# A change to a kernel

A Trainium2 kernel in raw Bass for eight cores. Each change is traced through the code before it is run; then its result is given, and at the end why.

## The inputs

From the reference program:

~~~python
kernel_name = 'mk_adaln_d1_jaxref_2048_d534ad'
def setup_inputs(seed: int = 0):
    np.random.seed(seed)
    _w = jnp.asarray
    def _L0_attn_setup():
        import jax, jax.numpy as jnp
        import numpy as np
        B, S, DIM = (2, 2048, 2048)
        NUM_HEADS, HEAD_DIM, KV_PER = (16, 128, 1)
        NUM_KV = NUM_HEADS * KV_PER
        QKV_OUT = (NUM_HEADS + 2 * NUM_KV) * HEAD_DIM
        key = jax.random.key(seed)
        k1, k2, k3 = jax.random.split(key, 3)
        x = jax.random.normal(k1, (B, S, DIM), dtype=jnp.float32)
        w_qkv = jax.random.normal(k2, (DIM, QKV_OUT), dtype=jnp.float32) * DIM ** (-0.5)
        w_out = jax.random.normal(k3, (NUM_HEADS * HEAD_DIM, DIM), dtype=jnp.float32) * (NUM_HEADS * HEAD_DIM) ** (-0.5)
        return {'x': x, 'w_qkv': w_qkv, 'w_out': w_out}
    _L0_attn_in = _L0_attn_setup()
    def _L0_ffn_setup():
        import jax, jax.numpy as jnp
        import numpy as np
        BLOCK_SIZE = 128
        TOP_K = 16
        key = jax.random.key(seed)
        ks = jax.random.split(key, 6)
        B, S, D = (4, 2048, 2048)
        I, R, NB = (8192, 128, 64)
        s = lambda k, shape, fan_in: jax.random.normal(k, shape, jnp.float32) * (1.0 / np.sqrt(fan_in))
        return {'x': jax.random.normal(ks[0], (B, S, D), jnp.float32), 'gate_w': s(ks[1], (I, D), D), 'up_w': s(ks[2], (I, D), D), 'down_w': s(ks[3], (D, I), I), 'router_w1': s(ks[4], (R, D), D), 'router_w2': s(ks[5], (NB, R), R)}
    _L0_ffn_in = _L0_ffn_setup()
    _L0_c = _w((lambda *s: np.random.randn(*s).astype(np.float32) * 0.05)(8, 2048))
    _L0_wmod = _w((lambda *s: np.random.randn(*s).astype(np.float32) * 0.05)(2048, 6 * 2048) * (2048 ** -0.5))
    _d = {
        "L0_attn_x": _L0_attn_in["x"],
        "L0_attn_w_qkv": _L0_attn_in["w_qkv"],
        "L0_attn_w_out": _L0_attn_in["w_out"],
        "L0_ffn_gate_w": _L0_ffn_in["gate_w"],
        "L0_ffn_up_w": _L0_ffn_in["up_w"],
        "L0_ffn_down_w": _L0_ffn_in["down_w"],
        "L0_ffn_router_w1": _L0_ffn_in["router_w1"],
        "L0_ffn_router_w2": _L0_ffn_in["router_w2"],
        "L0_c": _L0_c,
        "L0_wmod": _L0_wmod,
    }
    _x0 = _d["L0_attn_x"]
    _d["L0_attn_x"] = jax.random.normal(jax.random.fold_in(jax.random.key(seed), 1), (8, 2048, 2048), dtype=_x0.dtype)
    del _x0
    return _d
~~~

## The kernel

This version passes the check below.

~~~python
import numpy as np
import concourse.bass as bass
import concourse.mybir as mybir
from concourse.bass_utils import run_bass_kernel_spmd
F32 = mybir.dt.float32
BF16 = mybir.dt.bfloat16
AF = mybir.ActivationFunctionType
OP = mybir.AluOpType
AX = mybir.AxisListType.X
S, D, NT, NDC, H, I, NB = 2048, 2048, 16, 16, 16, 8192, 64
EXP_BIAS = -12.0
QK_SCALE = 1.0 / 128.0 ** 0.5
NSLOT = H * 32
GRP = 8
NGRP = NB // GRP
class Chain:
    def __init__(self, e, sem):
        self.e, self.sem, self.n = e, sem, 0
    def step(self, ins):
        ins.then_inc(self.sem, 1)
        self.n += 1
    def last(self):
        if self.n:
            self.e.wait_ge(self.sem, self.n)
class Fills:
    def __init__(self):
        self.v, self.q, self.k, self.tr = {}, {}, {}, {}
        self.n = 0
        for s in range(4):
            for t in range(4):
                self.v[0, 4 * s + t] = self.take()
            self.q[0, s] = self.take()
            self.k[0, s] = self.take()
        for s in range(NSLOT):
            if self.has_tr(s):
                self.tr[self.tr_of(s)] = self.take()
            if s % 2 == 0:
                f = self.at(s)
                if f:
                    kind, a, b = f
                    {"v": self.v, "q": self.q, "k": self.k}[kind][a, b] = self.take()
        self.tr[63] = self.take()
    def take(self):
        self.n += 1
        return self.n - 1
    @staticmethod
    def has_tr(s):
        return s % 8 == 2 and s >= 10
    @staticmethod
    def tr_of(s):
        return (s - 10) // 8
    @staticmethod
    def at(s):
        h, r = divmod(s, 32)
        j = r // 2
        if h < 14:
            if j % 2 == 1:
                return "v", h // 2 + 1, (h % 2) * 8 + j // 2
            j //= 2
        elif h == 15 or j >= 8:
            return None
        return ("q" if j < 4 else "k"), h + 1, j % 4
    @staticmethod
    def piece(s):
        k = {0: 0, 2: 1, 3: 2, 4: 3, 6: 4}.get(s % 8)
        return None if k is None or 5 * (s // 8) + k >= 256 else 5 * (s // 8) + k
    def w_last(self, w):
        return (self.q if w % 2 == 0 else self.k)[w // 2, 3]
FILL = Fills()
def ffn_round(r):
    first = ((0, 0), (0, 1), (0, 2), (1, 0), (1, 1), (1, 2), (0, 3), (1, 3))
    return first[r] if r < 8 else divmod(r, 4)
BLOCK_END = {}
for _r in range(4 * NB):
    BLOCK_END[ffn_round(_r)[0]] = _r
def build_nc():
    nc = bass.Bass("TRN2", target_bir_lowering=False)
    x_hbm = nc.dram_tensor("x", [S, D], F32, kind="ExternalInput").ap()
    c_h = nc.dram_tensor("c", [1, D], F32, kind="ExternalInput").ap()
    wmod_h = nc.dram_tensor("wmod", [6 * D, D], F32, kind="ExternalInput").ap()
    wqk_h = nc.dram_tensor("wqk", [H * 2 * 128, D], F32, kind="ExternalInput").ap()
    wv_h = nc.dram_tensor("wv", [8 * 128, 2 * D], F32, kind="ExternalInput").ap()
    wout_h = nc.dram_tensor("w_out", [4 * 128, 8192], F32, kind="ExternalInput").ap()
    wgu_h = nc.dram_tensor("wgu", [I, 2 * D], F32, kind="ExternalInput").ap()
    wd_h = nc.dram_tensor("wd", [I, D], F32, kind="ExternalInput").ap()
    r1_h = nc.dram_tensor("r1T", [128, D], F32, kind="ExternalInput").ap()
    r2_h = nc.dram_tensor("r2T", [128, NB], F32, kind="ExternalInput").ap()
    y_hbm = nc.dram_tensor("y", [S, D], F32, kind="ExternalOutput").ap()
    acc_h = nc.dram_tensor("acc", [S, D], F32, kind="Internal").ap()
    vec_h = nc.dram_tensor("vec", [2, D], F32, kind="Internal").ap()
    maskT_h = nc.dram_tensor("maskT", [NB, S], BF16, kind="Internal").ap()
    def alloc(name, shape, dt):
        return nc.alloc_sbuf_tensor(name, shape, dt).ap()
    ident = alloc("ident", [128, 128], BF16)
    identf = alloc("identf", [128, 128], F32)
    r2T = alloc("r2T_sb", [128, NB], F32)
    modv = alloc("modv", [128, 96], F32)
    parts = alloc("parts", [128, 256], F32)
    ca1 = alloc("ca1", [128, 16], F32)
    cb1 = alloc("cb1", [128, 16], F32)
    gcol = alloc("gcol", [128, 32], F32)
    gtmp = alloc("gtmp", [128, 32], F32)
    bnst = alloc("bnst", [128, 24], F32)
    mv = alloc("mv", [128, 32], F32)
    lnt = alloc("lnt", [128, 8], F32)
    rstd = alloc("rstd", [128, 16], F32)
    nmr = alloc("nmr", [128, 16], F32)
    inv4 = alloc("inv4", [128, 8], F32)
    m8 = alloc("m8", [128, 8], F32)
    R1 = alloc("R1", [128, 32768], BF16)
    R2 = alloc("R2", [128, 32768], BF16)
    M = alloc("M", [128, 37952], BF16)
    PS = nc.alloc_psum_tensor("PS", [128, 4096], F32).ap()
    def bank(i):
        return PS[:, 512 * i:512 * (i + 1)]
    def bankb(i):
        return bank(i).bitcast(BF16)
    def mb(byte, n):
        return M[:, byte // 2:byte // 2 + n]
    def mf(byte, n):
        return M[:, byte // 2:byte // 2 + 2 * n].bitcast(F32)
    hT = R1.rearrange("p (c t) -> p c t", c=16)
    combT = R2.rearrange("p (c t) -> p c t", c=16)
    h2T = combT
    x_a = [R2[:, 4096 * j:4096 * (j + 1)].bitcast(F32) for j in range(8)]
    pt = [mb(2048 * j, 1024) for j in range(2)]
    qT = [mb(4096 + 8192 * j, 2048) for j in range(2)]
    kT = [mb(8192 + 8192 * j, 2048) for j in range(2)]
    vv = [mb(20480 + 8256 * j, 4128).rearrange("p (t h j) -> p t h j", t=16, h=2) for j in range(2)]
    cst = [mb(36992 + 1024 * j, 512) for j in range(2)]
    wqk = [mb(39040 + 4096 * j, 2048).rearrange("p (c j) -> p c j", c=16) for j in range(3)]
    wv = [mb(51328 + 8192 * j, 4096).rearrange("p (c j) -> p c j", c=16) for j in range(2)]
    wm = [mb(67712 + 1024 * j, 512) for j in range(4)]
    silu_rep = mb(71808, 2048)
    wm_p = [mb(4096 + 4096 * j, 2048) for j in range(8)]
    c_rep = x_a[7]
    xs = [mf(b, 2048) for b in (51328, 59520, 4096, 20480, 12288)]
    ga_rep = mf(39040, 2048)
    lo = [mb(47232 + 1024 * j, 512) for j in range(4)]
    f32b = [mf(2048 * j, 512) for j in range(2)]
    r1f = xs[1]
    r1hi = mb(67712, 2048).rearrange("p (c j) -> p c j", c=16)
    r1lo = mb(71808, 2048).rearrange("p (c j) -> p c j", c=16)
    rr = mf(32832, 512)
    lg = mf(34880, 256)
    lz = mf(35904, 64)
    lz2 = mf(36160, 64)
    mask_tm = mb(36416, 256)
    mask_fm = mb(36928, 512)[0:64, :]
    wo = [R1[:, 8192 * j:8192 * (j + 1)].rearrange("p (c j) -> p c j", c=16) for j in range(4)]
    gu = [R1[:, 4096 * j:4096 * (j + 1)].rearrange("p (a c j) -> p a c j", a=2, c=16) for j in range(3)]
    hid = R1[:, 16384:32768].rearrange("p (b t) -> p b t", b=GRP)
    mrep = [mb(39040 + 1024 * j, 512) for j in range(8)]
    sil = [mb(28736 + 1024 * j, 512) for j in range(2)]
    um = [mb(30784 + 1024 * j, 512) for j in range(2)]
    wd = [mb(b + 4096 * j, 2048) for b in (4096, 51328) for j in range(4)]
    ys = [mf(20480, 2048), R1[:, 12288:16384].bitcast(F32), mf(67712, 2048)]
    gb_rep = [mf(0, 1024), mf(47232, 1024)]
    def sem(name):
        return nc.alloc_semaphore(name)
    s_gi, s_mk4 = sem("gp_init"), sem("mask_part")
    s_con, s_one, s_c, s_r2 = sem("con"), sem("ones"), sem("c_in"), sem("r2_in")
    s_dv = sem("dve_step")
    s_silu = sem("silu_c")
    s_wmp = [sem(f"wmp_in{j}") for j in range(8)]
    s_wm = [sem(f"wm_in{j}") for j in range(4)]
    s_mod, s_ca1, s_stt = sem("mod"), sem("ca1"), sem("mod_piece")
    s_xa = [sem(f"x_in{j}") for j in range(8)]
    s_var, s_rt, s_ln, s_xh = sem("ln_var"), sem("ln_root"), sem("ln_stat"), sem("xhat")
    s_t, s_ta, s_td = sem("x_tr"), sem("x_ev_act"), sem("x_ev_dve")
    s_wqk = [sem(f"wqk_in{j}") for j in range(3)]
    s_wv = [sem(f"wv_in{j}") for j in range(2)]
    s_u, s_ue = sem("fill_mm"), sem("fill_ev")
    s_s, s_exp, s_pv, s_cst = sem("s_mm"), sem("exp"), sem("pv_mm"), sem("norm")
    s_gc, s_vec, s_ga, s_gb = sem("gate_cols"), sem("vec_out"), sem("ga_in"), sem("gb_in")
    s_cb1 = sem("cb1")
    s_wo = [sem(f"wo_in{j}") for j in range(4)]
    s_r1, s_r1s = sem("r1_in"), sem("r1_split")
    s_op, s_x1 = sem("op_mm"), sem("x1")
    s_xs = [sem(f"xs_in{j}") for j in range(5)]
    s_xo = [sem(f"x1_out{j}") for j in range(5)]
    s_var2, s_rt2, s_ln2, s_xh2 = sem("ln2_var"), sem("ln2_root"), sem("ln2_stat"), sem("xhat2")
    s_t2, s_f, s_hi, s_lo = sem("h2_tr"), sem("h2_f32"), sem("h2_hi"), sem("h2_lo")
    s_z, s_rr, s_lg, s_mk = sem("rz_mm"), sem("rr"), sem("lg_mm"), sem("mask")
    s_mt, s_mf, s_mo = sem("mask_tr"), sem("mask_fm"), sem("mask_out")
    s_mr = [sem(f"mrep_in{j}") for j in range(8)]
    s_gu = [sem(f"gu_in{j}") for j in range(3)]
    s_wd = [sem(f"wd_in{j}") for j in range(8)]
    s_g, s_up, s_si, s_um, s_hid = sem("g_mm"), sem("u_mm"), sem("silu"), sem("um"), sem("hid")
    s_dn, s_y = sem("dn_mm"), sem("y_add")
    s_yi = [sem(f"y_in{j}") for j in range(3)]
    s_yo = [sem(f"y_out{j}") for j in range(3)]
    def pe_fill(e, u, kind, a, b, first, last):
        dst = bank(6 + u % 2)
        if first == 0:
            if u >= 2:
                e.wait_ge(s_ue, u - 1)
            if kind == "v":
                e.wait_ge(s_wv[a % 2], 16 * (a // 2 + 1))
            else:
                w = 2 * a + (kind == "k")
                e.wait_ge(s_wqk[w % 3], 16 * (w // 3 + 1))
        for dc in range(first, last):
            if kind == "v":
                mm = e.matmul(dst[:, 0:256], hT[:, dc, b * 128:(b + 1) * 128], wv[a % 2][:, dc, :],
                              start=(dc == 0), stop=(dc == 15))
            else:
                w = 2 * a + (kind == "k")
                mm = e.matmul(dst, wqk[w % 3][:, dc, :], hT[:, dc, b * 512:(b + 1) * 512],
                              start=(dc == 0), stop=(dc == 15))
        if last == 16:
            mm.then_inc(s_u, 1)
    def pe_head_tr(e, qi):
        u = FILL.tr[qi]
        e.wait_ge(s_ue, u - 1)
        e.wait_ge(s_cst, qi + 1)
        for st in range(4):
            mm = e.matmul(bankb(6 + u % 2)[:, st * 128:(st + 1) * 128],
                          cst[qi % 2][:, st * 128:(st + 1) * 128], ident,
                          start=(st == 0), stop=(st == 3), is_transpose=True)
        mm.then_inc(s_u, 1)
    def pe_x_tr(e, t, strip, dc):
        if t >= 4:
            e.wait_ge(s_ta if t % 2 == 0 else s_td, (t - 4) // 2 + 1)
        for k in range(4):
            i = 4 * strip + k
            if dc == 0:
                e.wait_ge(s_xh, i + 1)
            mm = e.matmul(bank(t % 4)[:, k * 128:(k + 1) * 128], x_a[i % 8][:, dc * 128:(dc + 1) * 128],
                          identf, start=(k == 0), stop=(k == 3), is_transpose=True)
        mm.then_inc(s_t, 1)
    def pe_scores(e, s):
        h, r = divmod(s, 32)
        q, g = divmod(r, 8)
        if s >= 2:
            e.wait_ge(s_exp, s - 1)
        if r == 0:
            e.wait_ge(s_ue, FILL.q[h, 3] + 1)
        if q == 0 and g % 2 == 0:
            e.wait_ge(s_ue, FILL.k[h, g // 2] + 1)
        for k in range(2):
            t = 2 * g + k
            mm = e.matmul(bank(2 * (s % 2) + k), kT[h % 2][:, t * 128:(t + 1) * 128],
                          qT[h % 2][:, q * 512:(q + 1) * 512], start=True, stop=True)
        mm.then_inc(s_s, 1)
    def pe_values(e, s):
        h, r = divmod(s, 32)
        q, g = divmod(r, 8)
        if h % 2 == 0 and q == 0:
            e.wait_ge(s_ue, FILL.v[h // 2, 2 * g + 1] + 1)
        if g == 0 and s:
            e.wait_ge(s_cst, s // 8)
        e.wait_ge(s_exp, s + 1)
        for k in range(2):
            for st in range(4):
                mm = e.matmul(bank(4 + st // 2)[:, (st % 2) * 129:(st % 2) * 129 + 129],
                              pt[s % 2][:, k * 512 + st * 128:k * 512 + (st + 1) * 128],
                              vv[(h // 2) % 2][:, 2 * g + k, h % 2, :],
                              start=(g == 0 and k == 0 and st % 2 == 0), stop=(g == 7 and k == 1),
                              skip_group_check=True)
        mm.then_inc(s_pv, 1)
    def pe_h2_tr(e, s, dc):
        t = 16 * s + dc
        if t >= 2:
            e.wait_ge(s_hi, t - 1)
        else:
            e.wait_ge(s_cst, 64)
        for k in range(4):
            i = 4 * s + k
            if dc == 0:
                e.wait_ge(s_xh2, i + 1)
            mm = e.matmul(bank(4 + t % 2)[:, k * 128:(k + 1) * 128], xs[i % 5][:, dc * 128:(dc + 1) * 128],
                          identf, start=(k == 0), stop=(k == 3), is_transpose=True)
        mm.then_inc(s_t2, 1)
        if dc >= 2:
            pe_router(e, s, dc - 2)
        if dc == 15:
            pe_router(e, s, 14)
            pe_router(e, s, 15)
    def pe_router(e, s, dc):
        t = 16 * s + dc
        if dc == 0:
            if s == 0:
                e.wait_ge(s_r1s, 8)
                e.wait_ge(s_ue, FILL.n)
            else:
                e.wait_ge(s_mf, s)
        e.wait_ge(s_hi, t + 1)
        hi_v = h2T[:, dc, s * 512:(s + 1) * 512]
        e.matmul(bank(6), r1hi[:, dc, :], hi_v, start=(dc == 0), stop=False)
        e.matmul(bank(6), r1lo[:, dc, :], hi_v, start=False, stop=False)
        e.wait_ge(s_lo, t + 1)
        e.matmul(bank(6), r1hi[:, dc, :], lo[t % 4], start=False, stop=(dc == 15)).then_inc(s_z, 1)
    def pe_logits(e, s):
        e.wait_ge(s_rr, s + 1)
        if s == 0:
            e.wait_ge(s_r2, 16)
            e.wait_ge(s_ue, FILL.n)
        else:
            e.wait_ge(s_mk, s)
        for tt in range(4):
            mm = e.matmul(bank(7)[:, tt * 64:(tt + 1) * 64], rr[:, tt * 128:(tt + 1) * 128], r2T,
                          start=True, stop=True, skip_group_check=True)
        mm.then_inc(s_lg, 1)
    def pe_mask_tr(e, s):
        e.wait_ge(s_mk, s + 1)
        for tt in range(4):
            mm = e.matmul(bankb(6)[0:64, tt * 128:(tt + 1) * 128], mask_tm[:, tt * 64:(tt + 1) * 64], ident,
                          start=(tt == 0), stop=(tt == 3), is_transpose=True)
        mm.then_inc(s_mt, 1)
    def pe(e):
        e.wait_ge(s_con, 4)
        t = 0
        for dc in range(NDC):
            for strip in range(2):
                pe_x_tr(e, t, strip, dc)
                t += 1
        u = 0
        for strip in range(4):
            if strip >= 2:
                for dc in range(NDC):
                    pe_x_tr(e, t, strip, dc)
                    t += 1
            done = (32, 32, 48, 64)[strip]
            e.wait_ge(s_ta, done // 2)
            e.wait_ge(s_td, done // 2)
            for k in range(4):
                pe_fill(e, u + k, "v", 0, 4 * strip + k, 0, 16)
            pe_fill(e, u + 4, "q", 0, strip, 0, 16)
            pe_fill(e, u + 5, "k", 0, strip, 0, 16)
            u += 6
        e.wait_ge(s_one, 2)
        pe_scores(e, 0)
        for s in range(NSLOT):
            if s + 1 < NSLOT:
                pe_scores(e, s + 1)
            if FILL.has_tr(s):
                pe_head_tr(e, FILL.tr_of(s))
            f = FILL.at(s - s % 2)
            if f:
                kind, a, b = f
                tile = {"v": FILL.v, "q": FILL.q, "k": FILL.k}[kind][a, b]
                pe_fill(e, tile, kind, a, b, 8 * (s % 2), 8 * (s % 2) + 8)
            pe_values(e, s)
        for i in range(NT):
            for n in range(4):
                k = 4 * i + n
                if k >= 4:
                    e.wait_ge(s_x1, k - 3)
                else:
                    e.wait_ge(s_exp, NSLOT)
                    e.wait_ge(s_wo[n], 16)
                if i % 4 == 0 and n == 0:
                    e.wait_ge(s_ue, FILL.tr[60 + i // 4] + 1)
                for c in range(16):
                    mm = e.matmul(bank(k % 4), combT[:, c, i * 128:(i + 1) * 128], wo[n][:, c, :],
                                  start=(c == 0), stop=(c == 15))
                mm.then_inc(s_op, 1)
                if k == 0:
                    pe_head_tr(e, 63)
                if i >= 4:
                    s = (i - 4) // 4
                    if i % 4 == 0 and n >= 2:
                        for dc in range(8 * n - 16, 8 * n - 8):
                            pe_h2_tr(e, s, dc)
                    if i % 4 == 1 and n == 0:
                        pe_logits(e, s)
                    if i % 4 == 1 and n == 3:
                        pe_mask_tr(e, s)
        for G in range(NGRP):
            for r in range(32 * G, 32 * G + 32):
                b, strip = ffn_round(r)
                if r < 2:
                    e.wait_ge(s_x1, 61 + 2 * r)
                else:
                    e.wait_ge(s_si, r - 1)
                e.wait_ge(s_gu[b % 3], 16 * (b // 3 + 1))
                e.wait_ge(s_hi, 16 * (strip + 1))
                for dc in range(16):
                    mm = e.matmul(bank(2 * (r % 2)), gu[b % 3][:, 0, dc, :],
                                  h2T[:, dc, strip * 512:(strip + 1) * 512],
                                  start=(dc == 0), stop=(dc == 15))
                mm.then_inc(s_g, 1)
                if r < 2:
                    e.wait_ge(s_x1, 62 + 2 * r)
                else:
                    e.wait_ge(s_um, r - 1)
                for dc in range(16):
                    mm = e.matmul(bank(2 * (r % 2) + 1), gu[b % 3][:, 1, dc, :],
                                  h2T[:, dc, strip * 512:(strip + 1) * 512],
                                  start=(dc == 0), stop=(dc == 15))
                mm.then_inc(s_up, 1)
                if 1 <= r <= 4:
                    for dc in range(4 * r - 4, 4 * r):
                        pe_h2_tr(e, 3, dc)
                if r == 5:
                    pe_logits(e, 3)
                if r == 6:
                    pe_mask_tr(e, 3)
            if G == 0:
                e.wait_ge(s_mf, 4)
            for i in range(NT):
                for n in range(4):
                    k = G * 64 + 4 * i + n
                    if k >= 4:
                        e.wait_ge(s_y, k - 3)
                    if i % 4 == 0 and n == 0:
                        e.wait_ge(s_hid, 32 * G + 29 + i // 4)
                    for b in range(GRP):
                        if i == 0 and n == 0:
                            e.wait_ge(s_wd[b], 16 * (G + 1))
                        mm = e.matmul(bank(4 + k % 4), hid[:, b, i * 128:(i + 1) * 128],
                                      wd[b][:, n * 512:(n + 1) * 512], start=(b == 0), stop=(b == GRP - 1))
                    mm.then_inc(s_dn, 1)
    def act_root(e, i, var, root):
        e.wait_ge(var, i + 1)
        e.activation(lnt[:, 1:2], lnt[:, 0:1], AF.Sqrt).then_inc(root, 1)
    def act_xhat(e, i):
        act_root(e, i, s_var, s_rt)
        e.wait_ge(s_ln, i + 1)
        e.activation(x_a[i % 8], x_a[i % 8], AF.Identity, scale=rstd[:, i:i + 1], bias=nmr[:, i:i + 1]
                     ).then_inc(s_xh, 1)
    def act_x_ev(e, t, strip, dc):
        e.wait_ge(s_t, t + 1)
        e.wait_ge(s_ca1, dc + 1)
        e.activation(hT[:, dc, strip * 512:(strip + 1) * 512], bank(t % 4), AF.Identity,
                     scale=ca1[:, dc:dc + 1], bias=modv[:, dc:dc + 1]).then_inc(s_ta, 1)
    def act_xhat2(e, i):
        e.wait_ge(s_ln2, i + 1)
        e.wait_ge(s_xo[i % 5], 16 * (i // 5 + 1))
        e.activation(xs[i % 5], xs[i % 5], AF.Identity, scale=rstd[:, i:i + 1], bias=nmr[:, i:i + 1]
                     ).then_inc(s_xh2, 1)
    def act_hi(e, s, dc):
        t = 16 * s + dc
        e.wait_ge(s_t2, t + 1)
        if t >= 2:
            e.wait_ge(s_lo, t - 1)
        else:
            e.wait_ge(s_cb1, 1)
        e.activation(f32b[t % 2], bank(4 + t % 2), AF.Identity, scale=cb1[:, dc:dc + 1],
                     bias=modv[:, 48 + dc:49 + dc]).then_inc(s_f, 1)
        e.activation(h2T[:, dc, s * 512:(s + 1) * 512], bank(4 + t % 2), AF.Identity,
                     scale=cb1[:, dc:dc + 1], bias=modv[:, 48 + dc:49 + dc]).then_inc(s_hi, 1)
    def act_rr(e, s):
        e.wait_ge(s_z, 16 * (s + 1))
        if s:
            e.wait_ge(s_lg, s)
        e.activation(rr, bank(6), AF.Silu).then_inc(s_rr, 1)
    def act(e):
        e.wait_ge(s_c, 16)
        e.activation(silu_rep, c_rep, AF.Silu).then_inc(s_silu, 1)
        for i in range(8):
            act_xhat(e, i)
        for dc in range(NDC):
            act_x_ev(e, 2 * dc, 0, dc)
        for i in range(8, 12):
            act_xhat(e, i)
        for dc in range(0, 8, 2):
            act_x_ev(e, 32 + dc, 2, dc)
        act_xhat(e, 12)
        for dc in range(8, 16, 2):
            act_x_ev(e, 32 + dc, 2, dc)
        for i in range(13, 16):
            act_xhat(e, i)
        for dc in range(0, 16, 2):
            act_x_ev(e, 48 + dc, 3, dc)
        for s in range(NSLOT):
            e.wait_ge(s_s, s + 1)
            if s >= 2:
                e.wait_ge(s_pv, s - 1)
            else:
                e.wait_ge(s_con, 5)
            e.activation(pt[s % 2], PS[:, 1024 * (s % 2):1024 * (s % 2) + 1024], AF.Exp,
                         bias=gtmp[:, 31:32], scale=QK_SCALE).then_inc(s_exp, 1)
        for i in range(NT):
            if i >= 4 and i % 4 == 0:
                for dc in range(16):
                    act_hi(e, i // 4 - 1, dc)
            act_root(e, i, s_var2, s_rt2)
            if i >= 4 and i % 4 == 0:
                act_rr(e, i // 4 - 1)
            act_xhat2(e, i)
        for r in range(4 * NB):
            if 2 <= r <= 5:
                for dc in range(4 * r - 8, 4 * r - 4):
                    act_hi(e, 3, dc)
            if r == 5:
                act_rr(e, 3)
            e.wait_ge(s_g, r + 1)
            if r >= 2:
                e.wait_ge(s_hid, r - 1)
            e.activation(sil[r % 2], bank(2 * (r % 2)), AF.Silu).then_inc(s_si, 1)
    def dve_var(e, c, i, done):
        c.last()
        c.step(e.bn_aggr(mv[:, 2 * i:2 * i + 2], bnst))
        c.last()
        e.tensor_scalar(lnt[:, 0:1], mv[:, 2 * i + 1:2 * i + 2], 1e-5, None, OP.add).then_inc(done, 1)
    def dve_rstd(e, c, i, var, root, done):
        ve, sd, r0, a, b = (lnt[:, j:j + 1] for j in range(5))
        e.wait_ge(root, i + 1)
        c.step(e.reciprocal(r0, sd))
        c.last()
        e.wait_ge(var, i + 1)
        c.step(e.scalar_tensor_tensor(a, r0, r0, ve, OP.mult, OP.mult))
        c.last()
        c.step(e.tensor_scalar(b, a, -0.5, 1.5, OP.mult, OP.add))
        c.last()
        c.step(e.tensor_mul(rstd[:, i:i + 1], r0, b))
        c.last()
        e.scalar_tensor_tensor(nmr[:, i:i + 1], mv[:, 2 * i:2 * i + 1], -1.0, rstd[:, i:i + 1],
                               OP.mult, OP.mult).then_inc(done, 1)
    def dve_stat(e, c, i):
        xt = x_a[i % 8]
        e.wait_ge(s_xa[i % 8], 16 * (i // 8 + 1))
        if i:
            e.wait_ge(s_ln, i)
        for q in range(4):
            c.step(e.bn_stats(bnst[:, 6 * q:6 * q + 6], xt[:, 512 * q:512 * (q + 1)]))
        dve_var(e, c, i, s_var)
    def dve_x_ev(e, t, strip, dc):
        e.wait_ge(s_t, t + 1)
        e.wait_ge(s_ca1, dc + 1)
        e.tensor_scalar(hT[:, dc, strip * 512:(strip + 1) * 512], bank(t % 4), ca1[:, dc:dc + 1],
                        modv[:, dc:dc + 1], OP.mult, OP.add).then_inc(s_td, 1)
    def dve_fill_ev(e, u, kind, a, b):
        e.wait_ge(s_u, u + 1)
        src = bank(6 + u % 2)
        if kind == "v":
            e.tensor_copy(vv[a % 2][:, b, :, 0:128], src[:, 0:256].rearrange("p (a c) -> p a c", a=2)
                          ).then_inc(s_ue, 1)
        else:
            dst = (qT if kind == "q" else kT)[a % 2]
            e.tensor_copy(dst[:, b * 512:(b + 1) * 512], src).then_inc(s_ue, 1)
    def dve_head_ev(e, qi):
        u = FILL.tr[qi]
        h, q = divmod(qi, 4)
        e.wait_ge(s_u, u + 1)
        e.tensor_copy(combT[:, h, q * 512:(q + 1) * 512], bankb(6 + u % 2)[:, 0:512]).then_inc(s_ue, 1)
    def dve_norm(e, c, qi):
        acc = PS[:, 2048:3072].rearrange("p (b r) -> p b r", b=2)[:, :, 0:258] \
            .rearrange("p b (a j) -> p b a j", a=2)
        iv = inv4[:, 4 * (qi % 2):4 * (qi % 2) + 4].rearrange("p (b a j) -> p b a j", b=2, a=2)
        e.wait_ge(s_pv, 8 * qi + 8)
        if qi >= 2:
            e.wait_ge(s_u, FILL.tr[qi - 2] + 1)
        c.step(e.reciprocal(iv, acc[:, :, :, 128:129]))
        c.last()
        e.tensor_tensor(cst[qi % 2].rearrange("p (b a j) -> p b a j", b=2, a=2), acc[:, :, :, 0:128],
                        iv.to_broadcast([128, 2, 2, 128]), OP.mult).then_inc(s_cst, 1)
    def dve_gates(e, c, g):
        src = modv[:, 32 + 48 * g:48 + 48 * g]
        ta, tb = gtmp[:, 0:16], gcol[:, 16 * g:16 * g + 16]
        c.last()
        c.step(e.tensor_scalar(ta, src, 0.0, 2.0, OP.is_ge, OP.mult))
        c.step(e.scalar_tensor_tensor(tb, src, -1.0, src, OP.mult, OP.max))
        c.last()
        c.step(e.tensor_scalar(ta, ta, -1.0, None, OP.add))
        c.last()
        e.scalar_tensor_tensor(tb, tb, 0.25, ta, OP.max, OP.mult).then_inc(s_gc, 1)
    def dve_x1(e, c, i, n):
        k = 4 * i + n
        if n == 0:
            e.wait_ge(s_xs[i % 5], 16 * (i // 5 + 1))
            if i == 0:
                e.wait_ge(s_ga, 16)
            else:
                e.wait_ge(s_ln2, i)
        e.wait_ge(s_op, k + 1)
        c.step(e.tensor_mul(bank(k % 4), bank(k % 4), ga_rep[:, n * 512:(n + 1) * 512]))
        c.last()
        xn = xs[i % 5][:, n * 512:(n + 1) * 512]
        e.tensor_add(xn, bank(k % 4), xn).then_inc(s_x1, 1)
        e.wait_ge(s_x1, k + 1)
        c.step(e.bn_stats(bnst[:, 6 * n:6 * n + 6], xn))
    def dve_ln2(e, c, i):
        dve_var(e, c, i, s_var2)
        dve_rstd(e, c, i, s_var2, s_rt2, s_ln2)
    def dve_lo(e, s, dc):
        t = 16 * s + dc
        e.wait_ge(s_f, t + 1)
        e.wait_ge(s_hi, t + 1)
        if t >= 4:
            e.wait_ge(s_z, t - 3)
        e.tensor_sub(lo[t % 4], f32b[t % 2], h2T[:, dc, s * 512:(s + 1) * 512]).then_inc(s_lo, 1)
    def dve_top(e, c, s):
        e.wait_ge(s_lg, s + 1)
        if s:
            e.wait_ge(s_mt, s)
        c.step(e.tensor_copy(lg, bank(7)[:, 0:256]))
        for tt in range(4):
            lgt = lg[:, tt * 64:(tt + 1) * 64]
            if tt:
                e.wait_ge(s_mk4, 3 * s + tt)
            elif s:
                e.wait_ge(s_mk, s)
            c.last()
            c.step(e.max(out=m8, in_=lgt))
            c.last()
            c.step(e.match_replace(out=lz, in_to_replace=m8, in_values=lgt, imm_value=-1e30))
            c.last()
            c.step(e.max(out=m8, in_=lz))
            c.last()
            c.step(e.match_replace(out=lz2, in_to_replace=m8, in_values=lz, imm_value=-1e30))
            c.last()
            e.tensor_tensor(mask_tm[:, tt * 64:(tt + 1) * 64], lgt, lz2, OP.not_equal
                            ).then_inc(s_mk4 if tt < 3 else s_mk, 1)
    def dve_mask_fm(e, s):
        e.wait_ge(s_mt, s + 1)
        if s:
            e.wait_ge(s_mo, 16 * s)
        e.tensor_copy(mask_fm, bankb(6)[0:64, 0:512]).then_inc(s_mf, 1)
    def dve_round(e, r):
        e.wait_ge(s_up, r + 1)
        e.wait_ge(s_mr[r % 8], 16 * (r // 8 + 1))
        b, strip = ffn_round(r)
        if r >= 2:
            e.wait_ge(s_hid, r - 1)
        e.tensor_mul(um[r % 2], bank(2 * (r % 2) + 1), mrep[r % 8]).then_inc(s_um, 1)
        e.wait_ge(s_um, r + 1)
        e.wait_ge(s_si, r + 1)
        if r // 32 and r % 32 == 0:
            e.wait_ge(s_dn, 64 * (r // 32))
        e.tensor_mul(hid[:, b % GRP, strip * 512:(strip + 1) * 512], um[r % 2], sil[r % 2]
                     ).then_inc(s_hid, 1)
    def dve(e):
        c = Chain(e, s_dv)
        e.memset(gtmp[:, 31:32], EXP_BIAS).then_inc(s_con, 1)
        e.wait_ge(s_silu, 1)
        t = 0
        for m in range(32):
            dc, half = divmod(m, 2)
            if m % 3 == 0 and m // 3 < 8:
                dve_stat(e, c, m // 3)
            if m % 3 == 1 and m // 3 < 8:
                dve_rstd(e, c, m // 3, s_var, s_rt, s_ln)
            e.wait_ge(s_wmp[m % 8], 16 * (m // 8 + 1))
            e.scalar_tensor_tensor(wm_p[m % 8], wm_p[m % 8], 1.0, silu_rep, OP.mult, OP.mult,
                                   accum_out=modv[:, 16 * half + dc:16 * half + dc + 1]).then_inc(s_mod, 1)
            if half == 1:
                e.wait_ge(s_mod, m + 1)
                e.tensor_scalar(ca1[:, dc:dc + 1], modv[:, 16 + dc:17 + dc], 1.0, None, OP.add
                                ).then_inc(s_ca1, 1)
                if dc >= 11:
                    dve_x_ev(e, 2 * (dc - 11) + 1, 1, dc - 11)
        for dc in range(5, NDC):
            dve_x_ev(e, 2 * dc + 1, 1, dc)
        e.memset(vv[0][:, :, :, 128:129], 1.0).then_inc(s_one, 1)
        e.memset(vv[1][:, :, :, 128:129], 1.0).then_inc(s_one, 1)
        e.wait_ge(s_one, 2)
        u = 0
        for strip in range(4):
            if strip >= 2:
                for dc in range(1, 16, 2):
                    dve_x_ev(e, 16 * strip + dc, strip, dc)
                    if strip == 2 and dc in (5, 13):
                        dve_stat(e, c, 12 + dc // 8)
                    if strip == 2 and dc in (7, 15):
                        dve_rstd(e, c, 12 + dc // 8, s_var, s_rt, s_ln)
            for k in range(4):
                dve_fill_ev(e, u + k, "v", 0, 4 * strip + k)
                if k == 0 and strip < 3:
                    dve_stat(e, c, (8, 10, 14)[strip])
                if k == 1 and strip < 3:
                    dve_rstd(e, c, (8, 10, 14)[strip], s_var, s_rt, s_ln)
                if k == 3 and strip < 3:
                    dve_stat(e, c, (9, 11, 15)[strip])
            dve_fill_ev(e, u + 4, "q", 0, strip)
            if strip < 3:
                dve_rstd(e, c, (9, 11, 15)[strip], s_var, s_rt, s_ln)
            dve_fill_ev(e, u + 5, "k", 0, strip)
            u += 6
        for s in range(NSLOT):
            if s % 2 == 1:
                f = FILL.at(s - 1)
                if f:
                    kind, a, b = f
                    tile = {"v": FILL.v, "q": FILL.q, "k": FILL.k}[kind][a, b]
                    dve_fill_ev(e, tile, kind, a, b)
            m = FILL.piece(s)
            if m is not None:
                q = m % 4
                e.wait_ge(s_wm[q], 16 * (m // 4 + 1))
                e.scalar_tensor_tensor(wm[q], wm[q], 1.0, silu_rep[:, q * 512:(q + 1) * 512],
                                       OP.mult, OP.mult, accum_out=parts[:, m:m + 1]).then_inc(s_stt, 1)
            if FILL.has_tr(s):
                dve_head_ev(e, FILL.tr_of(s))
            if s % 8 == 7:
                dve_norm(e, c, s // 8)
            if s == 104:
                e.wait_ge(s_stt, 64)
                c.step(e.reduce_sum(modv[:, 32:48], parts[:, 0:64].rearrange("p (t k) -> p t k", k=4), axis=AX))
                dve_gates(e, c, 0)
            if s == 412:
                e.wait_ge(s_stt, 256)
                c.step(e.reduce_sum(modv[:, 48:96], parts[:, 64:256].rearrange("p (t k) -> p t k", k=4),
                                    axis=AX))
                dve_gates(e, c, 1)
                e.tensor_scalar(cb1, modv[:, 64:80], 1.0, None, OP.add).then_inc(s_cb1, 1)
                c.last()
            if 456 <= s < 472 and s % 2 == 0:
                j = (s - 456) // 2
                cols = slice(512 * (j % 4), 512 * (j % 4) + 512)
                hi_v = r1hi.rearrange("p c j -> p (c j)")[:, cols]
                e.wait_ge(s_r1, 16)
                if j < 4:
                    e.tensor_copy(hi_v, r1f[:, cols]).then_inc(s_r1s, 1)
                else:
                    e.wait_ge(s_r1s, 4)
                    e.tensor_sub(r1lo.rearrange("p c j -> p (c j)")[:, cols], r1f[:, cols], hi_v
                                 ).then_inc(s_r1s, 1)
        dve_head_ev(e, 63)
        for i in range(NT):
            s = i // 4 - 1
            for n in range(4):
                dve_x1(e, c, i, n)
                if i >= 4 and i % 4 == 0 and n >= 2:
                    for dc in range(8 * n - 16, 8 * n - 8):
                        dve_lo(e, s, dc)
            dve_ln2(e, c, i)
            if i >= 4 and i % 4 == 0:
                dve_top(e, c, s)
            if i >= 5 and i % 4 == 1:
                dve_mask_fm(e, i // 4 - 1)
        for G in range(NGRP):
            for r in range(32 * G, 32 * G + 32):
                if r == 6:
                    dve_top(e, c, 3)
                    dve_mask_fm(e, 3)
                dve_round(e, r)
                if 1 <= r <= 4:
                    for dc in range(4 * r - 4, 4 * r):
                        dve_lo(e, 3, dc)
            if G == 0:
                e.wait_ge(s_gb, 32)
            for i in range(NT):
                k0 = G * 16 + i
                yt = ys[k0 % 3]
                e.wait_ge(s_yi[k0 % 3], 16 * (k0 // 3 + 1))
                for n in range(4):
                    k = 4 * k0 + n
                    bk = bank(4 + k % 4)
                    e.wait_ge(s_dn, k + 1)
                    c.step(e.tensor_mul(bk, bk, gb_rep[n // 2][:, (n % 2) * 512:(n % 2) * 512 + 512]))
                    c.last()
                    yn = yt[:, n * 512:(n + 1) * 512]
                    e.tensor_add(yn, bk, yn).then_inc(s_y, 1)
    def sp_x2(e, i):
        if i >= 5:
            e.wait_ge(s_t2, 16 * ((i - 5) // 4 + 1))
        e.dma_start(xs[i % 5], x_hbm[i * 128:(i + 1) * 128, :]).then_inc(s_xs[i % 5], 16)
    def sp_mask(e, r):
        b, strip = ffn_round(r)
        if r >= 8:
            e.wait_ge(s_hid, r - 7)
        e.dma_start(mrep[r % 8], maskT_h[b:b + 1, strip * 512:(strip + 1) * 512].broadcast_to([128, 512])
                    ).then_inc(s_mr[r % 8], 16)
    def sp_y_load(e, k):
        i = k % 16
        if k >= 3:
            e.wait_ge(s_yo[k % 3], 16 * (k // 3))
        if k >= 16:
            e.wait_ge(s_yo[(k - 16) % 3], 16 * ((k - 16) // 3 + 1))
        e.dma_start(ys[k % 3], acc_h[i * 128:(i + 1) * 128, :]).then_inc(s_yi[k % 3], 16)
    def sp_mask_out(e, s):
        e.wait_ge(s_mf, s + 1)
        e.dma_start(maskT_h[:, s * 512:(s + 1) * 512], mask_fm).then_inc(s_mo, 16)
    def sp(e):
        e.dma_start(c_rep, c_h.broadcast_to([128, D])).then_inc(s_c, 16)
        e.dma_start(r2T, r2_h).then_inc(s_r2, 16)
        for i in range(16):
            if i == 7:
                e.wait_ge(s_silu, 1)
            if i >= 8:
                e.wait_ge(s_t, 31 if i < 12 else 32)
            e.dma_start(x_a[i % 8], x_hbm[i * 128:(i + 1) * 128, :]).then_inc(s_xa[i % 8], 16)
        e.wait_ge(s_gc, 1)
        e.dma_start(vec_h[0:1, :].rearrange("a (k p) -> (a p) k", p=128), gcol[:, 0:16],
                    allow_slow_non_contiguous=True).then_inc(s_vec, 16)
        e.wait_ge(s_gc, 2)
        e.dma_start(vec_h[1:2, :].rearrange("a (k p) -> (a p) k", p=128), gcol[:, 16:32],
                    allow_slow_non_contiguous=True).then_inc(s_vec, 16)
        e.wait_ge(s_u, FILL.v[7, 15] + 1)
        e.dma_start(r1f, r1_h).then_inc(s_r1, 16)
        sp_x2(e, 0)
        e.wait_ge(s_u, FILL.k[15, 3] + 1)
        e.wait_ge(s_vec, 32)
        e.dma_start(ga_rep, vec_h[0:1, :].broadcast_to([128, D])).then_inc(s_ga, 16)
        e.wait_ge(s_pv, 448)
        sp_x2(e, 3)
        e.wait_ge(s_r1s, 8)
        sp_x2(e, 1)
        e.wait_ge(s_s, 480)
        sp_x2(e, 2)
        e.wait_ge(s_s, 512)
        sp_x2(e, 4)
        for i in range(NT):
            e.wait_ge(s_x1, 4 * (i + 1))
            e.dma_start(acc_h[i * 128:(i + 1) * 128, :], xs[i % 5]).then_inc(s_xo[i % 5], 16)
            if i >= 4 and i % 4 == 0:
                for j in range(i + 1, min(i + 5, NT)):
                    sp_x2(e, j)
            if i >= 5 and i % 4 == 1:
                sp_mask_out(e, i // 4 - 1)
        e.wait_ge(s_mo, 48)
        for r in range(6):
            sp_mask(e, r)
        e.wait_ge(s_vec, 32)
        e.wait_ge(s_z, 64)
        e.wait_ge(s_lo, 64)
        e.wait_ge(s_hi, 64)
        for hf in range(2):
            e.dma_start(gb_rep[hf], vec_h[1:2, hf * 1024:(hf + 1) * 1024].broadcast_to([128, 1024])
                        ).then_inc(s_gb, 16)
        sp_mask_out(e, 3)
        e.wait_ge(s_mo, 64)
        for j in range(5):
            e.wait_ge(s_xo[j], 16 * ((NT - 1 - j) // 5 + 1))
        e.wait_ge(s_t2, 64)
        e.wait_ge(s_op, 64)
        for r in range(6, 12):
            sp_mask(e, r)
        for G in range(NGRP):
            for r in range(max(12, 32 * G), 32 * G + 32):
                sp_mask(e, r)
            for i in range(NT):
                k = G * 16 + i
                if G == 0 and i == 0:
                    sp_y_load(e, 0)
                    sp_y_load(e, 1)
                e.wait_ge(s_y, 4 * (k + 1))
                dst = acc_h if G < NGRP - 1 else y_hbm
                e.dma_start(dst[i * 128:(i + 1) * 128, :], ys[k % 3]).then_inc(s_yo[k % 3], 16)
                if k + 2 < 16 * NGRP:
                    sp_y_load(e, k + 2)
        for j in range(3):
            e.wait_ge(s_yo[j], 16 * len([k for k in range(16 * NGRP) if k % 3 == j]))
    def gp_wqk(e, w):
        if w >= 3:
            e.wait_ge(s_u, FILL.w_last(w - 3) + 1)
        e.dma_start(wqk[w % 3].rearrange("p c j -> p (c j)"), wqk_h[w * 128:(w + 1) * 128, :]
                    ).then_inc(s_wqk[w % 3], 16)
    def gp_wv(e, p):
        if p >= 2:
            e.wait_ge(s_u, FILL.v[p - 2, 15] + 1)
        e.dma_start(wv[p % 2].rearrange("p c j -> p (c j)"), wv_h[p * 128:(p + 1) * 128, :]
                    ).then_inc(s_wv[p % 2], 16)
    def gp_wm(e, m):
        if m >= 4:
            e.wait_ge(s_stt, m - 3)
        j, q = divmod(m, 4)
        n = 32 + j
        e.dma_start(wm[m % 4], wmod_h[n * 128:(n + 1) * 128, q * 512:(q + 1) * 512]).then_inc(s_wm[m % 4], 16)
    def gp_gu(e, b):
        if b >= 3:
            e.wait_ge(s_up, BLOCK_END[b - 3] + 1)
        e.dma_start(gu[b % 3].rearrange("p a c j -> p (a c j)"), wgu_h[b * 128:(b + 1) * 128, :]
                    ).then_inc(s_gu[b % 3], 16)
    def gp(e):
        e.memset(ident, 0.0).then_inc(s_gi, 1)
        e.memset(identf, 0.0).then_inc(s_gi, 1)
        e.wait_ge(s_gi, 2)
        e.affine_select(out=ident, in_=ident, compare_op=OP.not_equal, fill=1.0, base=0,
                        pattern=[[-1, 128]], channel_multiplier=1).then_inc(s_con, 2)
        e.affine_select(out=identf, in_=identf, compare_op=OP.not_equal, fill=1.0, base=0,
                        pattern=[[-1, 128]], channel_multiplier=1).then_inc(s_con, 2)
        for m in range(32):
            if m >= 8:
                e.wait_ge(s_mod, m - 7)
            dc, half = divmod(m, 2)
            n = 16 * half + dc
            e.dma_start(wm_p[m % 8], wmod_h[n * 128:(n + 1) * 128, :]).then_inc(s_wmp[m % 8], 16)
            if m == 27:
                gp_wv(e, 0)
        gp_wqk(e, 0)
        gp_wqk(e, 1)
        gp_wqk(e, 2)
        gp_wv(e, 1)
        for m in range(4):
            gp_wm(e, m)
        for s in range(NSLOT):
            if s % 16 == 0 and s // 16 + 3 < 32:
                gp_wqk(e, s // 16 + 3)
            if s % 64 == 0 and s // 64 + 2 < 8:
                gp_wv(e, s // 64 + 2)
            m = FILL.piece(s)
            if m is not None and m + 4 < 256:
                gp_wm(e, m + 4)
        e.wait_ge(s_u, FILL.k[15, 3] + 1)
        for n in range(4):
            e.dma_start(wo[n].rearrange("p c j -> p (c j)"), wout_h[n * 128:(n + 1) * 128, :]
                        ).then_inc(s_wo[n], 16)
        e.wait_ge(s_op, 61)
        gp_gu(e, 0)
        e.wait_ge(s_op, 62)
        gp_gu(e, 1)
        gp_gu(e, 2)
        for b in range(NB):
            G, j = divmod(b, GRP)
            if j == 0:
                if G:
                    e.wait_ge(s_dn, 64 * G)
                else:
                    e.wait_ge(s_t2, 64)
            e.dma_start(wd[j], wd_h[b * 128:(b + 1) * 128, :]).then_inc(s_wd[j], 16)
            if b + 3 < NB:
                gp_gu(e, b + 3)
    with nc.Block() as block:
        @block.tensor
        def _(e):
            pe(e)
        @block.scalar
        def _(e):
            act(e)
        @block.vector
        def _(e):
            dve(e)
        @block.sync
        def _(e):
            sp(e)
        @block.gpsimd
        def _(e):
            gp(e)
    return nc
_CACHE = {}
def _get_nc():
    if "nc" not in _CACHE:
        _CACHE["nc"] = build_nc()
    return _CACHE["nc"]
def kernel(**inputs):
    nc = _get_nc()
    def arr(name):
        return np.asarray(inputs[name], dtype=np.float32)
    x = np.ascontiguousarray(arr("L0_attn_x"))
    c_all = np.ascontiguousarray(arr("L0_c"))
    w = arr("L0_attn_w_qkv").reshape(16, 128, 3, 16, 128)
    wqk = w[:, :, 0:2].transpose(3, 2, 1, 0, 4)
    wv = w[:, :, 2].reshape(16, 128, 8, 256).transpose(2, 1, 0, 3)
    wo = arr("L0_attn_w_out").reshape(16, 128, 4, 512).transpose(2, 1, 0, 3)
    g = arr("L0_ffn_gate_w").reshape(64, 128, 16, 128).transpose(0, 3, 2, 1)
    u = arr("L0_ffn_up_w").reshape(64, 128, 16, 128).transpose(0, 3, 2, 1)
    shared = {
        "wmod": np.ascontiguousarray(arr("L0_wmod").T),
        "wqk": np.ascontiguousarray(wqk).reshape(16 * 2 * 128, 2048),
        "wv": np.ascontiguousarray(wv).reshape(1024, 4096),
        "w_out": np.ascontiguousarray(wo).reshape(512, 8192),
        "wgu": np.ascontiguousarray(np.stack([g, u], axis=2)).reshape(8192, 4096),
        "wd": np.ascontiguousarray(arr("L0_ffn_down_w").T),
        "r1T": np.ascontiguousarray(arr("L0_ffn_router_w1").reshape(128, 16, 128).transpose(2, 1, 0)
                                    ).reshape(128, 2048),
        "r2T": np.ascontiguousarray(arr("L0_ffn_router_w2").T),
    }
    per_core = []
    for core in range(8):
        m = dict(shared)
        m["x"] = np.ascontiguousarray(x[core])
        m["c"] = np.ascontiguousarray(c_all[core:core + 1])
        per_core.append(m)
    res = run_bass_kernel_spmd(nc, per_core, core_ids=list(range(8)))
    return np.stack([res.results[i]["y"] for i in range(8)], axis=0)
~~~

## The check

Each version is built for the chip and then run in the instruction-level simulator with its race detector on. The run must end, and the outputs must be finite and agree with the reference within bounds. A version can fail by a data race, a semaphore race, a deadlock, NaN or inf, wrong values, a read of memory that it has not written, or a refusal by the build. The simulator fills memory that was never written with NaN and refuses most reads of bytes that still belong to an earlier tile.

## Change 1, to the kernel above

~~~diff
--- before.py
+++ after.py
@@ -439,8 +439,9 @@
             e.wait_ge(s_cb1, 1)
         e.activation(f32b[t % 2], bank(4 + t % 2), AF.Identity, scale=cb1[:, dc:dc + 1],
                      bias=modv[:, 48 + dc:49 + dc]).then_inc(s_f, 1)
-        e.activation(h2T[:, dc, s * 512:(s + 1) * 512], bank(4 + t % 2), AF.Identity,
-                     scale=cb1[:, dc:dc + 1], bias=modv[:, 48 + dc:49 + dc]).then_inc(s_hi, 1)
+        if dc % 2 == 0:
+            e.activation(h2T[:, dc, s * 512:(s + 1) * 512], bank(4 + t % 2), AF.Identity,
+                         scale=cb1[:, dc:dc + 1], bias=modv[:, 48 + dc:49 + dc]).then_inc(s_hi, 1)
     def act_rr(e, s):
         e.wait_ge(s_z, 16 * (s + 1))
         if s:
@@ -578,6 +579,9 @@
     def dve_lo(e, s, dc):
         t = 16 * s + dc
         e.wait_ge(s_f, t + 1)
+        if dc % 2 == 1:
+            e.wait_ge(s_hi, t)
+            e.tensor_copy(h2T[:, dc, s * 512:(s + 1) * 512], f32b[t % 2]).then_inc(s_hi, 1)
         e.wait_ge(s_hi, t + 1)
         if t >= 4:
             e.wait_ge(s_z, t - 3)
~~~

### Trace

1. Hunk 1, `act_hi`: the second activation, which writes `h2T[:, dc, strip]` and increments `s_hi`, now runs only for even `dc`. The `f32b[t % 2]` activation with `s_f` still runs for every tile. Hunk 2, `dve_lo`: for odd `dc` the Vector engine waits `s_hi >= t`, copies `f32b[t % 2]` into `h2T[:, dc, strip]`, and increments `s_hi`. The later `s_hi >= t + 1` wait and the subtraction stay. Touched: `f32b`, `h2T`, banks 4 and 5, `s_hi`.

2. Operand legality. The new copy reads an fp32 [128, 512] tile in SBUF and writes bf16 [128, 512] in SBUF. No PSUM operand and no accumulation are involved. The rounding source is the same affine value, so the numbers would match when the order holds. Nothing here refuses the build.

3. Counts. Each strip still gives 16 `s_hi` increments, 8 from ScalarE and 8 from VectorE, 64 in all. `e.wait_ge(s_hi, 64)` in `sp` and `e.wait_ge(s_hi, 16 * (strip + 1))` in the FFN can therefore still be reached.

4. Does the moved increment close a wait cycle? At i = 4, tiles 0 to 7 go out after n = 2, and VectorE reaches `dve_lo` for 0 to 7 after its n = 2 add. Tile 1: `s_f >= 2` comes from ScalarE without needing tile 1's `s_hi`, and `s_hi >= 1` comes from tile 0. Tile 8 on the PE needs `s_hi >= 7`, supplied inside that batch. `dve_lo(7)` needs `s_z >= 4`, whose routers are issued by `pe_h2_tr(5)`. In the FFN, `pe_h2_tr(51)` in r = 1 needs `s_hi >= 50`, including tile 49 from VectorE after `dve_round(1)`. That round needs `s_up >= 2` and `s_si >= 2`, both issued ahead of it. No cycle is found.

5. Is `f32b` safe? Tile t + 2 overwrites slot t % 2, and `act_hi` waits `s_lo >= t + 1` for it. The subtraction of tile t follows the copy and waits `s_hi >= t + 1`. With counts arriving in tile order, this reuse is held by `s_lo`.

6. Are the `s_hi` increments in tile order? Before the change one engine made all of them. Now tile 1 is VectorE's and tile 2 is ScalarE's. What must precede ScalarE's increment for tile 2? `e.wait_ge(s_t2, 3)` and `e.wait_ge(s_lo, 1)`. The transpose of tile 2 needs `s_hi >= 1`, which tile 0 supplies. `s_lo >= 1` is the subtraction of tile 0, which VectorE performs before it issues tile 1's copy. Neither condition includes tile 1's copy.

7. So after `s_lo` = 1, two chains run freely. VectorE: copy of tile 1, `s_hi` + 1. ScalarE: `f32b[0]`, then `h2T` of tile 2, `s_hi` + 1. The Trainium skill's overview says engines run in parallel and synchronize only through semaphores, so relative speed orders nothing.

8. Who waits on value 2? `pe_router(e, 0, 1)` waits `s_hi >= 2` and then reads `h2T[:, 1, 0:512]`; `pe_h2_tr` for tile 3 also waits `s_hi >= 2`. The value can be tile 0 plus tile 1, or tile 0 plus tile 2. In the second case the first `r1hi` matmul may read tile 1 before VectorE has written it. The later `s_lo >= 2` wait comes only after both `hi_v` matmuls.

9. Does VectorE's own wait repair this? `e.wait_ge(s_hi, t)` for t = 1 asks only for tile 0, and its following `s_hi >= 2` can be met by ScalarE's tile 2 while its own copy is unfinished. The subtraction could then read `h2T` behind that copy; the Vector engine page warns that a same-engine read after write needs a semaphore.

10. A middle and a last trip: for t = 17, tile 18 on ScalarE needs `s_lo >= 17` and `s_t2 >= 19`, which again leave out copy 17. For t = 61, tile 62 needs `s_lo >= 61`, likewise. At t = 63 no later ScalarE increment exists, so the final 64 is sound. The existing `s_con`, also incremented by two engines, differs: its wait for 4 cannot be met without both GpSimd increments of 2.

11. Ranking: the ambiguous `s_hi` wait exists for nearly every odd tile, and the stale `h2T` reads are its consequence. On a likely timing the copy wins and values come out right, but the unordered increments remain for the detector. The forecast is a semaphore race on `s_hi`, with a data race on `h2T` the nearest alternative.

Verdict before the run: it fails with a semaphore race (chance of passing: 6 in 100).

### Result

The version failed with a semaphore race.

~~~text
SemaphoreRace: DVE (I-32461) waits for semaphore $178 h2_hi >= 2, which can be met by DVE (I-32460) (incremented it to 2) and also by Activation (I-29176) (incremented it to 3): on hardware the wait may pass after either.
~~~

## Trying a fix

Steps 6 to 9 found it: `h2_hi` is `s_hi`, the wait for 2 is `dve_lo`'s `e.wait_ge(s_hi, t + 1)` at t = 1, and ScalarE's tile 2 supplies the competing increment. ScalarE must wait for the preceding odd copy before its even `h2T` write; this orders the increments for every waiter.

~~~diff
--- before.py
+++ after.py
@@ -441,4 +441,6 @@
                      bias=modv[:, 48 + dc:49 + dc]).then_inc(s_f, 1)
         if dc % 2 == 0:
+            if t:
+                e.wait_ge(s_hi, t)
             e.activation(h2T[:, dc, s * 512:(s + 1) * 512], bank(4 + t % 2), AF.Identity,
                          scale=cb1[:, dc:dc + 1], bias=modv[:, 48 + dc:49 + dc]).then_inc(s_hi, 1)
~~~

Even tile t now increments only after t earlier increments, and odd tiles already wait for t, so each `s_hi` value names one tile and the total stays 64. The new risk is a deadlock. Copy t - 1 needs `s_f` >= t, which ScalarE issued earlier, and `dve_lo(t - 2)` needs only `s_z` >= t - 5. The batches at n = 2, n = 3 and in the FFN supply these too, so that risk looks small. Chance of passing: 93 in 100.

The patched version passed the check.

The run confirms that ordering the increments ends the semaphore race, with no deadlock; the patched version was not run on a chip. It cures the fault with more order than the data need. ScalarE's even `h2T` write gives up its overlap with the preceding copy. The activations of tile t + 1 lose no overlap with that copy: they already wait for `s_lo` >= t, which follows copy t - 1. "must wait" is too strong: a separate semaphore for the copies, with every wait recounted, would also serve. "needs only" is false: `dve_lo(t - 2)` also waits for `s_f` and `s_hi` >= t - 1.

## Why change 1 failed

An increment that a wait for at least a count did not count must be ordered after that wait, or after the increments that the wait counted, unless, as with `s_con`, the wait cannot be met without all the increments that it counted. ScalarE's increment for tile 2 was ordered after neither the wait for 2 nor VectorE's increment for tile 1. In the passing kernel the same wait was safe, because ScalarE alone incremented `s_hi`, in strict FIFO.

A chip could be harmed (not run): an early pass lets `pe_router` or the subtraction read `h2T` unwritten for that tile, and the Vector engine page says that a same-engine read after write needs a semaphore.

The trace in hindsight. The forecast was right. Step 6 decided it, and step 9 named the very wait in the message; both hold. Step 10's samples at 17 and 61 recount correctly. Step 11's "On a likely timing the copy wins" was a guess; the printed order of the two increments agrees with its first half for tile 1, and the message says nothing of the values. The stale `h2T` read in `pe_router` was not reported by itself. It shares the cause, and the patched version lacks it because each value of `s_hi` now stands for a fixed set of finished tiles.

To carry over. When part of a stream of tiles moves to a second engine but keeps the old semaphore, check for each intermediate wait whether the other engine's next increment can arrive first; a correct final total does not protect the waits before it.
